# A change to a kernel

A Trainium2 kernel in raw Bass. Each change is traced through the code before it is run; then its result is given, and at the end why.

## The inputs

The reference program's inputs, by name, type and shape:

~~~text
L0_attn_x: float32 [16, 512, 256]
L0_attn_w_q: float32 [16, 256]
L0_attn_b_q: float32 [16]
L0_attn_w_k: float32 [16, 256]
L0_attn_b_k: float32 [16]
L0_ffn_weight: float32 [256, 256]
L1_attn_qkv_w: float32 [256, 768]
L1_attn_c1: float32 []
L1_attn_c2: float32 []
L1_attn_conv1_w: float32 [4, 1, 3]
L1_attn_gn_g: float32 [4]
L1_attn_gn_b: float32 [4]
L1_attn_conv2_w: float32 [1, 4, 3]
L1_attn_conv2_b: float32 [1]
L1_attn_ch_w1: float32 [256, 64]
L1_attn_ch_b1: float32 [64]
L1_attn_ch_w2: float32 [64, 256]
L1_attn_ch_b2: float32 [256]
L1_attn_proj_w: float32 [256, 256]
L1_attn_proj_b: float32 [256]
L1_ffn_shared_w1: float32 [512, 256]
L1_ffn_shared_w2: float32 [256, 512]
L1_ffn_expert_w1: float32 [8, 512, 256]
L1_ffn_expert_w2: float32 [8, 256, 512]
L1_ffn_router_w: float32 [8, 256]
L1_ffn_ln_gamma: float32 [256]
L1_ffn_ln_beta: float32 [256]
~~~

## The kernel

This version passes the check below. Parts that the changes do not touch are left out, as marked.

~~~python
import numpy as np
import concourse.bass as bass
from concourse import mybir
from contextlib import ExitStack
F32 = mybir.dt.float32
F32R = mybir.dt.float32r
F16 = mybir.dt.float16
BF16 = mybir.dt.bfloat16
I32 = mybir.dt.int32
ALU = mybir.AluOpType
ACT = mybir.ActivationFunctionType
AX = mybir.AxisListType
P = 128
B, SEQ, D = 16, 512, 256
TOK = B * SEQ
NT = SEQ // P
NTILE = TOK // P
DC = D // P
QK = 16
RED = D // 4
FF = 512
FC = FF // P
NE = 8
# ... lines 24 to 38 left out
assert NEARLY <= -(-(BEARLY * SEQ - NE * (SLOT - 1)) // SLOT)
# ... lines 40 to 43 left out
LN_EPS = 1e-5
# ... lines 45 to 51 left out
T_UP = 2.0 ** 10
OFF = [P * sum(NT - i for i in range(k)) for k in range(NT + 1)]
# ... lines 54 to 60 stand in the diff
    "gnb": 1, "gup": FC, "gsilu": FC, "gSh": 1, "gSl": 1, "gdown": NGT, "gy": 1, "gx": 1,
    "gn": NGT,
}
def at(name, b, i=0):
    return PER[name] * b + i + 1
# ... lines 66 to 68 left out
def program(nc, t, ctx):
    pe, act, dve, pool, sp = nc.tensor, nc.scalar, nc.vector, nc.gpsimd, nc.sync
    here = [-(-nc.sbuf_base // 64) * 64]
    def sb(name, shape, dt=F32):
        size = 4 if dt in (F32, F32R, I32) else 2
        for d in shape[1:]:
            size *= d
        at_ = here[0]
        here[0] = -(-(at_ + size) // 32) * 32
        assert here[0] <= nc.sbuf_usable_end, (name, here[0])
        return nc.alloc_sbuf_tensor_at(name, list(shape), dt, offset=at_, align_bytes=32)
    def ring(name, n, shape, dt=F32):
        return [sb(f"{name}{i}", shape, dt) for i in range(n)]
    banks = [ctx.enter_context(nc.psum_tensor(f"bank{i}", [P, BANK], F32)) for i in range(8)]
    hrec = nc.dram_tensor("hrec", [ROWS, HREC], F16)
    rrec = nc.dram_tensor("rrec", [ROWS, RREC], F32)
    ident = sb("ident", [P, P])
    ident16 = sb("ident16", [P, P], F16)
# ... lines 87 to 92 left out
    before = sb("before", [P, P], BF16)
# ... lines 94 to 101 left out
    wqk = sb("wqk", [P, DC, P])
    bqk = sb("bqk", [P, 1])
# ... lines 104 to 120 left out
    WCh = sb("WCh", [P, DC, 2 * D], F16)
    WCl = sb("WCl", [P, DC, 2 * D], F16)
    wvT = sb("wvT", [P, DC, D])
    RW3 = sb("RW3", [P, DC, 3, NE], BF16)
    E1T = sb("E1T", [P, NE + 1, DC, FF], F16)
    E2T = sb("E2T", [P, NE + 1, FC, D], F16)
    e1s = sb("e1s", [P, NE + 1, FC])
    e1b = sb("e1b", [P, NE + 1, FC])
    bet16 = sb("bet16", [P, DC, 2], F16)
# ... lines 130 to 150 left out
    NM = ring("NM", 2, [P, NT], F32R)
    RI = ring("RI", 2, [P, NT])
    bst = ring("bst", 4, [P, NT, 6])
    mv = ring("mv", 4, [P, NT, 2])
    rstd = ring("rstd", 4, [P, NT])
# ... lines 156 to 161 stand in the diff
    SUMS = ring("SUMS", 2, [P, DC])
    R1 = sb("R1", [RED, 1])
    CHW = sb("CHW", [P, DC])
    QS = ring("QS", 2, [P, GC, 6])
    WT = ring("WT", 2, [P, GB, NT])
    OH = sb("OH", [P, NTILE, NE], BF16)
    GATE = sb("GATE", [P, NTILE])
    ACC = ring("ACC", 2, [P, NE], BF16)
# ... lines 170 to 173 left out
    pos = ring("pos", 2, [P, NT], I32)
# ... lines 175 to 183 left out
    Gid = ring("Gid", NGI, [P, NGT], I32)
# ... lines 185 to 203 left out
    epsx = sb("epsx", [P, GB * CH * NT])
    X2, x2_at = [], []
# ... lines 206 to 215 stand in the diff
    Sl = sb("Sl", [P, FC, SEQ], F16)
    R = ring("R", 2, [P, NT, RREC])
# ... lines 218 to 224 left out
    e2v0 = sb("e2v0", [P, 2, DC * FF], F16)
# ... lines 226 to 230 left out
    hpad0 = sb("hpad0", [P, HREC], F16)
# ... lines 232 to 239 left out
    ev = sb("ev", [P, 2, DC * FF], F16)
# ... lines 241 to 243 left out
    XT = sb("XT", [P, DC, SEQ])
    Qs = sb("Qs", [P, SEQ], F32R)
    Ks = sb("Ks", [P, SEQ], F32R)
    PT = ring("PT", 2, [P, OFF[NT]])
    X = ring("X", 2, [P, NT, D + 1])
    X1 = sb("X1", [P, NT, D])
    T1h = sb("T1h", [P, DC, SEQ], F32R)
    T1l = sb("T1l", [P, DC, SEQ], F32R)
    U = ring("U", NU // 2, [P, NT, D])
    u_late = here[0]
    U += [sb(f"U{i}", [P, NT, D]) for i in range(NU // 2, NU)]
    TTh = sb("TTh", [P, DC, SEQ], F16)
    TTl = sb("TTl", [P, DC, SEQ], F16)
    PS = sb("PS", [P, DC, D])
    Mh = sb("Mh", [P, DC, D], F16)
    Ml = sb("Ml", [P, DC, D], F16)
    front_end = here[0]
    here[0] = front
    G_r = ring("G_r", NGR, [P, NGT, RREC])
    G_T = ring("G_T", NGH, [P, 2, DC, SLOT], F16)
    G_y = ring("G_y", NGY, [P, NGT, D])
    G_S = ring("G_S", 2, [P, FC, SLOT])
    assert here[0] <= u_late
    here[0] = u_late
    G_S.append(sb("G_S2", [P, FC, SLOT]))
    split = [sb(f"split{i}", [P, 2, FC, SLOT], F16) for i in range(1)]
    hpad = sb("hpad", [P, HREC], F16)
# ... lines 271 to 274 left out
    for i in (3, 2, 1):
        here[0] = x2_at[i]
        split.insert(0, sb(f"split{i}", [P, 2, FC, SLOT], F16))
# ... lines 278 to 284 stand in the diff
    q1_end = sb("q1_end", [P, NE])
# ... lines 286 to 316 left out
    names = (
# ... lines 318 to 324 stand in the diff
    xv = t["x"].rearrange("(b j p) d -> b p j d", j=NT, p=P)
    xTv = t["xT"].rearrange("(c p) (b n) -> b p c n", p=P, n=SEQ)
# ... lines 327 to 339 left out
    first = [(wqk[:], t["wqk"].rearrange("(c p) m -> p c m", p=P), "wqk"), (bqk[:], t["bqk"], "bqk"),
             (w0[:], t["w0"].rearrange("(c p) i -> p c i", p=P), "w0l"),
# ... lines 342 to 364 left out
    def sp_program():
        def htr(b):
            if not 0 <= b < B:
                return
# ... lines 369 to 377 stand in the diff
            if b >= 2:
# ... lines 379 to 424 left out
        def maxima(b):
            if not NROW <= b < B:
                return
            with nc.allow_non_contiguous_dma(reason="a column of each tile into one row"):
                for j in range(NT):
                    sp.wait_ge(s["max"], at("max", b, j))
                    sp.dma_start(Qs[96:97, j * P:(j + 1) * P].bitcast(F32), NM[b % 2][:, j:j + 1].bitcast(F32)).then_inc(s["nmd"], 16)
        sp.dma_start(wqk[:], first[0][1]).then_inc(s["wqk"], 16)
# ... lines 433 to 494 left out
        def rload(w):
# ... lines 496 to 505 left out
            if w >= NGR:
                sp.wait_ge(s["gx"], at("gx", w - NGR))
                sp.wait_ge(s["veg"], w - NGR + 1)
# ... lines 509 to 562 left out
    def pe_program():
# ... lines 564 to 591 left out
        def scoreT(b, k):
            if not 0 <= b < B:
                return
            if b < NROW:
                pe.wait_ge(s["nmr"], at("nmr", b))
            else:
                pe.wait_ge(s["nmd"], 16 * NT * (b - NROW + 1))
            if k >= 2:
                pe.wait_ge(s["exp"], at("exp", b, k - 2))
# ... lines 601 to 603 left out
        def pv(b, i):
# ... lines 605 to 608 left out
            pe.wait_ge(s["exp"], at("exp", b, i + 2 if i < 2 else 3))
# ... lines 610 to 616 left out
        def x1T(b, c):
# ... lines 618 to 623 left out
            pe.wait_ge(s["x1c"], at("x1c", b, 3))
# ... lines 625 to 642 left out
        def x2T(b, c):
# ... lines 644 to 647 left out
            pe.wait_ge(s["x2s"], at("x2s", b, 3))
# ... lines 649 to 651 left out
        def gate1(b):
# ... lines 653 to 656 left out
            pe.wait_ge(s["TTh"], at("TTh", b, 1))
# ... lines 658 to 662 left out
        def gate2(b):
            if not 0 <= b < B:
                return
            pe.wait_ge(s["gate_r"], at("gate_r", b))
# ... lines 667 to 691 left out
        def fuse(b):
            if not 0 <= b < B:
                return
            pe.wait_ge(s["PS"], at("PS", b))
# ... lines 696 to 756 left out
            pe.matmul(banks[2][:, 0:GB], ones_m[:], o_s[:], start=True, stop=True).then_inc(s["osum"], 1)
# ... lines 758 to 764 stand in the diff
                pe.wait_ge(s["y"], at("y", b - 1, 3))
            else:
                pe.wait_ge(s["place"], at("place", b - 1, 0))
# ... lines 768 to 774 stand in the diff
            if not 0 <= b < B:
# ... lines 776 to 782 stand in the diff
                pe.wait_ge(s["place"], at("place", last_router, 0))
# ... lines 784 to 788 left out
                    pe.wait_ge(s["y"], at("y", b - 1, 3))
# ... lines 790 to 796 stand in the diff
                return
# ... lines 798 to 844 left out
        def rest_gate():
# ... lines 846 to 850 left out
            last.then_inc(s["csum"], 1)
# ... lines 852 to 911 left out
        def guard_bias(w):
# ... lines 913 to 922 left out
            last.then_inc(s["bias"], 1)
# ... lines 924 to 1382 left out
    def act_program():
        def qk(b):
# ... lines 1385 to 1389 left out
            act.activation(Qs[0:64, :], banks[0][0:64, :], ACT.Identity, bias=bqk[0:64, :])
            act.activation(Ks[0:64, :], banks[0][64:128, :], ACT.Identity, bias=bqk[64:128, :])
            act.activation(Qs[64:128, :], banks[0][0:64, :], ACT.Identity, bias=bqk[0:64, :]).then_inc(s["qkhi"], 1)
        def exp(b, k):
# ... lines 1394 to 1398 left out
            act.activation(PT[b % 2][:, OFF[k]:OFF[k + 1]], banks[(1, 0)[k % 2]][:, 0:(NT - k) * P], ACT.Exp).then_inc(s["exp"], 1)
        def nmr_(b):
# ... lines 1401 to 1403 left out
            act.activation(Qs[96:97, :], banks[0][0:1, :], ACT.Copy).then_inc(s["nmr"], 1)
# ... lines 1405 to 1412 stand in the diff
            act.wait_ge(s["x2"], at("x2", b, j // 2))
            if b * NT + j >= 2:
                act.wait_ge(s["sq2"], NT * b + j - 1)
            if b >= 2 and j == 0:
                act.wait_ge(s["ve1"], b - 1)
            act.activation(junk2[:, j % 2, :], X2[b % NX2][:, j, :], ACT.Square, scale=D ** -0.5 / T_UP,
                           accum_out=SQ2[b % 2][:, j:j + 1]).then_inc(s["sq2"], 1)
        def x2s(b, j):
            if not 0 <= b < B:
                return
            if j == 0:
                act.wait_ge(s["rs1"], b + 1)
                act.wait_ge(s["sq2"], at("sq2", b, 3))
            x = X2[b % NX2][:, j, :]
            act.activation(x, x, ACT.Copy, scale=R2[b % 2][:, j:j + 1]).then_inc(s["x2s"], 1)
        def sq3(b, j):
# ... lines 1429 to 1431 left out
            if b * NT + j >= 2:
                act.wait_ge(s["sq3"], NT * b + j - 1)
            if b >= 2 and j == 0:
                act.wait_ge(s["ve2"], b - 1)
            act.activation(junk3[:, j % 2, :], X2[b % NX2][:, j, :], ACT.Square, scale=D ** -0.5,
                           accum_out=SQ3[b % 2][:, j:j + 1]).then_inc(s["sq3"], 1)
        def T1h_(b, c):
# ... lines 1439 to 1443 left out
            act.activation(T1h[:, c, :], banks[3][:], ACT.Copy).then_inc(s["T1h"], 1)
        def TTh_(b, c):
# ... lines 1446 to 1452 left out
            act.activation(TTh[:, c, :], banks[3][:], ACT.Copy, accum_out=SUMS[b % 2][:, c:c + 1]).then_inc(s["TTh"], 1)
        def gate_r(b):
# ... lines 1455 to 1459 left out
            act.activation(R1[:], banks[4][0:RED, 0:1], ACT.Relu, bias=cb1[:], scale=1.0 / (SEQ * T_UP)).then_inc(s["gate_r"], 1)
        def gexp(b):
# ... lines 1462 to 1464 left out
            act.activation(CHW[:], CHW[:], ACT.Exp, scale=-1.0).then_inc(s["gexp"], 1)
        def PS_(b):
# ... lines 1467 to 1473 left out
            act.activation(PS[:, 0, :], pw[:, 0, :], ACT.Copy, scale=CHW[:, 0:1])
            act.activation(PS[:, 1, :], pw[:, 1, :], ACT.Copy, scale=CHW[:, 1:2]).then_inc(s["PS"], 1)
        def Mh_(b):
# ... lines 1477 to 1481 left out
            act.activation(Mh[:, :, 0:D], banks[4][:].rearrange("p (m n) -> p m n", m=DC), ACT.Copy).then_inc(s["Mh"], 1)
# ... lines 1483 to 1489 left out
        def oexp(g):
# ... lines 1491 to 1493 left out
            act.activation(o_e[:], o_e[:], ACT.Exp, scale=-1.0).then_inc(s["oexp"], 1)
# ... lines 1495 to 1499 left out
        def hh(b):
            if not 0 <= b < B:
                return
# ... lines 1503 to 1509 stand in the diff
        def rexp(b):
# ... lines 1511 to 1513 left out
            act.activation(r_lg[:], r_lg[:], ACT.Exp, scale=hdn[:]).then_inc(s["rexp"], 1)
        def silu(b, f):
# ... lines 1516 to 1520 left out
            act.activation(S[f % 2][:], banks[(7, 6)[f % 2]][:], ACT.Silu, bias=e1b[:, NE, f:f + 1],
                           scale=e1s[:, NE, f:f + 1]).then_inc(s["silu"], 1)
        def Sh_(b, f):
# ... lines 1524 to 1528 left out
            act.activation(Sh[:, f, :], S[f % 2][:], ACT.Copy, scale=sdn[:, 0:1]).then_inc(s["Sh"], 1)
        def map_r0(q):
# ... lines 1531 to 1533 left out
            for c in range(FC):
                last = act.activation(e1n[:, c, :], e1n[:, c, :], ACT.Identity, bias=rne[:, 0:1], scale=esr[:, 0, c:c + 1])
            last.then_inc(s["eround0"], 1)
        def map_r1(q):
# ... lines 1538 to 1541 left out
            for c in range(DC):
                last = act.activation(w[:, c, :], w[:, c, :], ACT.Identity, bias=rne[:, 0:1], scale=esr[:, 1, c:c + 1])
            last.then_inc(s["eround1"], 1)
        def map_E0(q):
# ... lines 1546 to 1548 left out
            b16 = banks[6 if q < 2 else 2][:].bitcast(F16)
            act.activation(E1T[:, expert(q), :, :], b16.rearrange("p (c m) -> p c m", m=FF), ACT.Copy).then_inc(s["ET0"], 1)
# ... lines 1551 to 1581 left out
        act.dma_start(bqk[:], first[1][1]).then_inc(s["bqk"], 16)
        act.dma_start(w0[:], first[2][1]).then_inc(s["w0l"], 16)
# ... lines 1584 to 1588 left out
        def gsilu(w, i):
# ... lines 1590 to 1611 left out
            for ff in (f0, f0 + 1):
                o = (ff - f0) * SLOT
                for a, b, e in [(0, SLOT, expert_of[w, 0])] if w < NF else [(j * P, (j + 1) * P, expert_of[w, j]) for j in range(NGT)]:
                    last = act.activation(G_S[w % NGS][:, ff, a:b], bk[:, o + a:o + b], ACT.Silu, bias=e1b[:, e, ff], scale=e1s[:, e, ff])
                last.then_inc(s["gsilu"], 1)
        def gSh(w):
# ... lines 1618 to 1627 left out
            act.activation(G_Sh[w % NGB], G_S[w % NGS][:], ACT.Copy, scale=sdn[:, 1:2]).then_inc(s["gSh"], 1)
        def gn(w, j):
# ... lines 1630 to 1633 left out
            act.activation(yj, yj, ACT.Identity, bias=gnb4[w % 4][:, j:j + 1], scale=rstd[w % 4][:, j:j + 1]).then_inc(s["gn"], 1)
# ... lines 1635 to 1638 left out
        exp(0, 0)
        exp(0, 1)
        exp(0, 2)
        exp(0, 3)
        map_r1(0)
        x1c(0, 0)
        x1c(0, 1)
        x1c(0, 2)
        qk(1)
# ... lines 1648 to 1655 stand in the diff
        sq2(0, 1)
        nmr_(1)
        sq2(0, 2)
        sq2(0, 3)
        exp(1, 0)
        exp(1, 1)
        exp(1, 2)
        exp(1, 3)
        x2s(0, 0)
        x2s(0, 1)
        x2s(0, 2)
        x2s(0, 3)
        TTh_(0, 0)
        TTh_(0, 1)
        x1c(1, 0)
        x1c(1, 1)
        x1c(1, 2)
        gate_r(0)
        map_r1(1)
        gexp(0)
# ... lines 1676 to 1683 stand in the diff
        exp(2, 0)
        sq2(1, 0)
        exp(2, 1)
        exp(2, 2)
        exp(2, 3)
        sq2(1, 1)
        sq2(1, 2)
        sq2(1, 3)
        map_E1(1)
        x2s(1, 0)
        x2s(1, 1)
        x2s(1, 2)
        x2s(1, 3)
        TTh_(1, 0)
        x1c(2, 0)
        x1c(2, 1)
        x1c(2, 2)
        TTh_(1, 1)
        U_(0, 0)
        x1c(2, 3)
# ... lines 1704 to 1712 stand in the diff
        sq2(2, 1)
# ... lines 1714 to 1716 left out
        sq2(2, 2)
        sq2(2, 3)
        exp(3, 0)
        x2s(2, 0)
        x2s(2, 1)
        x2s(2, 2)
        exp(3, 1)
        exp(3, 2)
        x2s(2, 3)
        exp(3, 3)
# ... lines 1727 to 1732 left out
        gate_r(2)
        sq3(0, 0)
        sq3(0, 1)
        sq3(0, 2)
        x1c(3, 0)
        gexp(2)
        for g in range(0, 6):
            sq3(2 * g, 3)
            qk(2 * g + 4)
            x1c(2 * g + 3, 1)
            PS_(2 * g + 2)
            x1c(2 * g + 3, 2)
# ... lines 1745 to 1752 stand in the diff
            exp(2 * g + 4, 0)
            exp(2 * g + 4, 1)
            sq3(2 * g + 1, 0)
            exp(2 * g + 4, 2)
            sq2(2 * g + 3, 0)
            sq2(2 * g + 3, 1)
            exp(2 * g + 4, 3)
            rexp(2 * g)
            silu(2 * g, 0)
            sq2(2 * g + 3, 2)
            sq2(2 * g + 3, 3)
# ... lines 1764 to 1767 left out
            x2s(2 * g + 3, 0)
            x2s(2 * g + 3, 1)
            x2s(2 * g + 3, 2)
            silu(2 * g, 2)
            x2s(2 * g + 3, 3)
# ... lines 1773 to 1776 left out
            sq3(2 * g + 1, 1)
            U_(2 * g + 2, 0)
            x1c(2 * g + 4, 0)
            sq3(2 * g + 1, 2)
            sq3(2 * g + 1, 3)
            TTh_(2 * g + 3, 1)
            U_(2 * g + 2, 1)
            gate_r(2 * g + 3)
            hh(2 * g + 1)
            x1c(2 * g + 4, 1)
# ... lines 1787 to 1796 stand in the diff
            Sh_(2 * g + 1, 0)
            silu(2 * g + 1, 1)
            sq2(2 * g + 4, 1)
            sq2(2 * g + 4, 2)
            sq2(2 * g + 4, 3)
            Sh_(2 * g + 1, 1)
            Mh_(2 * g + 3)
            x2s(2 * g + 4, 0)
            silu(2 * g + 1, 2)
            x2s(2 * g + 4, 1)
            x2s(2 * g + 4, 2)
            silu(2 * g + 1, 3)
            exp(2 * g + 5, 0)
            x2s(2 * g + 4, 3)
            exp(2 * g + 5, 1)
            exp(2 * g + 5, 2)
            exp(2 * g + 5, 3)
# ... lines 1814 to 1822 left out
            x1c(2 * g + 5, 0)
            gate_r(2 * g + 4)
            sq3(2 * g + 2, 0)
            sq3(2 * g + 2, 1)
            sq3(2 * g + 2, 2)
            gexp(2 * g + 4)
        x1c(15, 1)
        sq3(12, 3)
        x1c(15, 2)
        x1c(15, 3)
        sq3(13, 0)
# ... lines 1834 to 1844 stand in the diff
        Mh_(14)
        Sh_(12, 0)
        sq2(15, 0)
        map_E1(8)
        sq2(15, 1)
        silu(12, 1)
        sq2(15, 2)
        sq2(15, 3)
# ... lines 1853 to 1856 left out
        x2s(15, 0)
        x2s(15, 1)
        silu(12, 3)
        x2s(15, 2)
        Sh_(12, 3)
        x2s(15, 3)
# ... lines 1863 to 1866 left out
        gate_r(15)
        hh(13)
        gexp(15)
# ... lines 1870 to 1979 left out
        for w in range(WLOOP, NG + 7):
            gSh(w - 4)
            gsilu(w - 3, 0)
            gn(w - 7, 1)
# ... lines 1984 to 2004 stand in the diff
            dve.wait_ge(s["sq2"], at("sq2", b, 3))
            dve.wait_ge(s["ve0"], b + 1)
            if b >= 1:
                dve.wait_ge(s["rs1"], b)
            dve.tensor_tensor(rstd[1][:], SQ2[b % 2][:], rstd[0][:], ALU.add).then_inc(s["ve1"], 1)
        def ve2(b):
            if not 0 <= b < B:
                return
            dve.wait_ge(s["sq3"], at("sq3", b, 3))
            if b >= 2:
                dve.wait_ge(s["rs2"], b - 1)
            dve.tensor_scalar(V3[b % 2][:, 0], SQ3[b % 2][:], 1.0 + LN_EPS, LN_EPS * LN_EPS * T_UP ** 2, ALU.mult, ALU.add)
            dve.tensor_scalar(V3[b % 2][:, 1], SQ3[b % 2][:], LN_EPS * T_UP ** 2, None, ALU.add).then_inc(s["ve2"], 1)
        def qklo(b):
            if not 0 <= b < B:
                return
            dve.wait_ge(s["qkhi"], at("qkhi", b))
            dve.scalar_tensor_tensor(Qs[32:64, :], banks[0][32:64, :], bqk[32:64, :], Qs[32:64, :].bitcast(F32), ALU.add, ALU.subtract)
            dve.scalar_tensor_tensor(Ks[64:96, :], banks[0][64:96, :], bqk[64:96, :], Ks[0:32, :].bitcast(F32),
                                     ALU.add, ALU.subtract).then_inc(s["qklo"], 1)
# ... lines 2025 to 2039 left out
        def x1(b, i):
            if not 0 <= b < B:
                return
            dve.wait_ge(s["rinv"], at("rinv", b, i))
# ... lines 2044 to 2058 stand in the diff
            dve.wait_ge(s["T1h"], at("T1h", b, c))
            dve.tensor_tensor(T1l[:, c, :], banks[3][:], T1h[:, c, :].bitcast(F32), ALU.subtract).then_inc(s["T1l"], 1)
        def x2(b, i):
# ... lines 2062 to 2064 left out
            dve.wait_ge(s["x1c"], at("x1c", b, 2 * i + 1))
# ... lines 2066 to 2069 left out
            dve.scalar_tensor_tensor(X2[b % NX2][:, o, :].rearrange("p j d -> p (j d)"), banks[3][:], sc0[:],
                                     X1[:, o, :].rearrange("p j d -> p (j d)"), ALU.mult, ALU.add).then_inc(s["x2"], 1)
# ... lines 2072 to 2079 left out
        def TTl_(b, c):
            if not 0 <= b < B:
                return
            dve.wait_ge(s["TTh"], at("TTh", b, c))
            dve.tensor_tensor(TTl[:, c, :], banks[3][:], TTh[:, c, :], ALU.subtract).then_inc(s["TTl"], 1)
        def qks(b, j):
# ... lines 2086 to 2091 left out
            dve.bn_stats(QS[g % 2][:, col, :], banks[(5, 5, 4, 5)[j]][:]).then_inc(s["qks"], 1)
        def chw(b, k):
            if not 0 <= b < B:
                return
            if k == 0:
                dve.wait_ge(s["gate2"], at("gate2", b))
                if b >= 1:
                    dve.wait_ge(s["PS"], at("PS", b - 1))
# ... lines 2100 to 2103 left out
            elif k == 2:
                dve.wait_ge(s["gexp"], at("gexp", b))
# ... lines 2106 to 2110 left out
        def Ml_(b):
            if not 0 <= b < B:
                return
            dve.wait_ge(s["Mh"], at("Mh", b))
            dve.tensor_tensor(Ml[:, :, 0:D], banks[4][:].rearrange("p (m n) -> p m n", m=DC), Mh[:, :, 0:D],
                              ALU.subtract).then_inc(s["Ml"], 1)
# ... lines 2117 to 2126 left out
        def hg(b, j):
            if not 0 <= b < B:
                return
            if j == 0:
                dve.wait_ge(s["rs2"], b + 1)
# ... lines 2132 to 2167 left out
        def Sl_(b, f):
# ... lines 2169 to 2171 left out
            dve.scalar_tensor_tensor(Sl[:, f, :], S[f % 2][:], sdn[:, 0:1], Sh[:, f, :], ALU.mult, ALU.subtract).then_inc(s["Sl"], 1)
# ... lines 2173 to 2193 left out
        def rg(b):
# ... lines 2195 to 2197 left out
            dve.wait_ge(s["rs2"], b + 1)
# ... lines 2199 to 2481 left out
        def guard(w, k):
# ... lines 2483 to 2505 left out
            elif k == 8:
                dve.wait_ge(s["bias"], w + 1)
# ... lines 2508 to 2512 left out
        def scale(k):
# ... lines 2514 to 2555 left out
        def rest(k):
# ... lines 2557 to 2560 left out
            if k == 0:
                dve.wait_ge(s["w0l"], 16)
# ... lines 2563 to 2608 left out
            elif k == 21:
                dve.wait_ge(s["csum"], 1)
# ... lines 2611 to 2661 left out
        dve.memset(rpad0[:, D:D + 1], LN_EPS).then_inc(s["vset"], 1)
# ... lines 2663 to 2670 left out
        dve.wait_ge(s["wqk"], 16)
        dve.tensor_scalar(wqk[:, :, 0:64], wqk[:, :, 0:64], QK ** -0.5, None, ALU.mult).then_inc(s["vset"], 1)
        dve.wait_ge(s["bqk"], 16)
        dve.tensor_scalar(bqk[0:64, :], bqk[0:64, :], QK ** -0.5, None, ALU.mult).then_inc(s["vset"], 1)
# ... lines 2675 to 2705 left out
        def gbn(w, j):
# ... lines 2707 to 2709 left out
            dve.bn_stats(bst[w % 4][:, j, :], G_y[w % NGY][:, j, :]).then_inc(s["bng"], 1)
        def gmv(w, j):
            if not 0 <= w < NG:
                return
            dve.wait_ge(s["bng"], NGT * w + j + 1)
            dve.bn_aggr(mv[w % 4][:, j, :], bst[w % 4][:, j, :]).then_inc(s["mvg"], 1)
        def gve(w):
            if not 0 <= w < NG:
                return
            dve.wait_ge(s["mvg"], NGT * (w + 1))
            if w >= 4:
                dve.wait_ge(s["gn"], at("gn", w - 4, NGT - 1))
            dve.tensor_tensor(rstd[w % 4][:, 0:NGT], mv[w % 4][:, 0:NGT, 1], G_r[w % NGR][:, :, D], ALU.add).then_inc(s["veg"], 1)
        def gnb_(w):
            if not 0 <= w < NG:
                return
            dve.wait_ge(s["rsg"], w + 1)
            dve.scalar_tensor_tensor(gnb4[w % 4][:], mv[w % 4][:, 0:NGT, 0], -1.0, rstd[w % 4][:, 0:NGT], ALU.mult, ALU.mult).then_inc(s["gnb"], 1)
        def gSl(w):
# ... lines 2729 to 2731 left out
            dve.scalar_tensor_tensor(G_Sl[w % NGB], G_S[w % NGS][:], sdn[:, 1:2], G_Sh[w % NGB], ALU.mult, ALU.subtract).then_inc(s["gSl"], 1)
# ... lines 2733 to 2747 left out
        scale(5)
        max_(0, 0)
        rest(5)
        scale(6)
        max_(0, 1)
        scale(7)
        max_(0, 2)
        scale(8)
        rest(6)
        scale(9)
# ... lines 2758 to 2760 left out
        scale(10)
        rest(9)
        scale(11)
# ... lines 2764 to 2766 left out
        scale(12)
        rest(11)
        map1(0, 1)
        scale(13)
        rest(12)
        map1(0, 2)
        scale(14)
        rest(13)
        scale(15)
        rest(14)
        rinv(0, 0)
        scale(16)
# ... lines 2779 to 2785 left out
        rest(19)
# ... lines 2787 to 2820 stand in the diff
        rest(40)
# ... lines 2822 to 2839 left out
        map0(1, 2)
        x2(0, 0)
        max_(1, 2)
        max_(1, 3)
        ve0(0)
        x2(0, 1)
        map0(1, 3)
        map0(1, 4)
        ve1(0)
        rinv(1, 0)
        rinv(1, 1)
# ... lines 2851 to 2876 stand in the diff
        ve0(1)
        chw(0, 2)
        qks(0, 1)
        qklo(2)
        chw(0, 3)
# ... lines 2882 to 2888 left out
        x2(1, 0)
        Ml_(0)
        qks(0, 3)
        x2(1, 1)
        ve1(1)
        guard(0, 0)
        rinv(2, 0)
# ... lines 2896 to 2918 stand in the diff
        T1l_(2, 0)
# ... lines 2920 to 2951 left out
        ve0(2)
        ve1(2)
# ... lines 2954 to 2972 left out
        ode(0, 21)
# ... lines 2974 to 2992 stand in the diff
        x3(0, 2)
        map0(2, 6)
# ... lines 2995 to 3006 stand in the diff
        qklo(4)
# ... lines 3008 to 3028 left out
        router(0, 2)
        router(0, 3)
        router(0, 4)
        router(0, 5)
        ve0(3)
        router(0, 6)
        x2(3, 1)
        place(0, 0)
        rinv(4, 0)
        x1(4, 0)
        Ml_(2)
        ve1(3)
        qks(2, 3)
        x3(1, 1)
        Sl_(0, 0)
        rinv(4, 1)
        x3(1, 2)
# ... lines 3046 to 3059 stand in the diff
        ve2(1)
# ... lines 3061 to 3067 stand in the diff
        TTl_(3, 1)
        hg(1, 0)
# ... lines 3070 to 3080 stand in the diff
        chw(3, 0)
        map0(3, 2)
        T1l_(4, 0)
        chw(3, 1)
        chw(3, 2)
        router(1, 0)
        router(1, 1)
        ve0(4)
        chw(3, 3)
        router(1, 2)
        rg(0)
        router(1, 3)
        router(1, 4)
# ... lines 3094 to 3113 left out
        ode(1, 5)
        place(1, 2)
        ode(1, 6)
        ode(1, 7)
        max_(5, 3)
        ve1(4)
        Sl_(1, 0)
        ode(1, 8)
        Sl_(1, 1)
        ode(1, 9)
# ... lines 3124 to 3139 left out
        for g in range(1, 6):
# ... lines 3141 to 3148 left out
            x1(2 * g + 3, 1)
            ode(g, 21)
# ... lines 3151 to 3180 stand in the diff
            router(2 * g - 1, 7)
            qklo(2 * g + 4)
# ... lines 3183 to 3207 left out
            router(2 * g, 1)
            router(2 * g, 2)
            router(2 * g, 3)
            router(2 * g, 4)
            router(2 * g, 5)
            ve0(2 * g + 3)
            router(2 * g, 6)
            x2(2 * g + 3, 1)
            place(2 * g, 0)
            r(2 * g - 1, 0)
            rinv(2 * g + 4, 0)
            x1(2 * g + 4, 0)
            Ml_(2 * g + 2)
            ve1(2 * g + 3)
            qks(2 * g + 2, 3)
            x3(2 * g + 1, 1)
            Sl_(2 * g, 0)
            rinv(2 * g + 4, 1)
            x3(2 * g + 1, 2)
# ... lines 3227 to 3241 stand in the diff
            ve2(2 * g + 1)
# ... lines 3243 to 3249 stand in the diff
            TTl_(2 * g + 3, 1)
            hg(2 * g + 1, 0)
# ... lines 3252 to 3262 stand in the diff
            chw(2 * g + 3, 0)
            map0(g + 3, 2)
            T1l_(2 * g + 4, 0)
            chw(2 * g + 3, 1)
            chw(2 * g + 3, 2)
            router(2 * g + 1, 0)
            router(2 * g + 1, 1)
            ve0(2 * g + 4)
            chw(2 * g + 3, 3)
            router(2 * g + 1, 2)
            rg(2 * g)
            router(2 * g + 1, 3)
            router(2 * g + 1, 4)
# ... lines 3276 to 3295 left out
            ode(g + 1, 5)
            place(2 * g + 1, 2)
            ode(g + 1, 6)
            ode(g + 1, 7)
            max_(2 * g + 5, 3)
            ve1(2 * g + 4)
            Sl_(2 * g + 1, 0)
            ode(g + 1, 8)
            Sl_(2 * g + 1, 1)
            ode(g + 1, 9)
# ... lines 3306 to 3331 left out
        ode(6, 21)
# ... lines 3333 to 3363 stand in the diff
        hg(12, 2)
# ... lines 3365 to 3368 left out
        qks(14, 0)
        y(11, 1)
        x3(13, 3)
        chw(14, 3)
        ve0(15)
        y(11, 2)
        T1l_(15, 0)
        y(11, 3)
        qks(14, 1)
# ... lines 3378 to 3398 left out
        router(12, 7)
        ve2(13)
        x2(15, 1)
        Sl_(12, 0)
        ve1(15)
        early(2)
        early(3)
        early(4)
# ... lines 3407 to 3700 left out
    def pool_program():
        def power1(b):
            if not 0 <= b < B:
                return
            pool.wait_ge(s["ve1"], b + 1)
            if b >= 2:
                pool.wait_ge(s["x2s"], at("x2s", b - 2, 3))
            pool.tensor_tensor(R2[b % 2][:], rstd[1][:], mhalf[:, 0:NT], ALU.pow).then_inc(s["rs1"], 1)
        def power2(b):
            if not 0 <= b < B:
                return
            pool.wait_ge(s["ve2"], b + 1)
# ... lines 3713 to 3715 left out
            pool.tensor_tensor(R3[b % 4][:].rearrange("p k j -> p (k j)"), V3[b % 2][:].rearrange("p k j -> p (k j)"), mhalf[:],
                               ALU.pow).then_inc(s["rs2"], 1)
# ... lines 3718 to 3722 left out
        def hl(b):
# ... lines 3724 to 3726 left out
            pool.tensor_tensor(HN[b % 2][:, :, 1, :], HG[:], HN[b % 2][:, :, 0, :], ALU.subtract).then_inc(s["hl"], 1)
        def hid(b):
# ... lines 3729 to 3735 left out
            pool.iota(R[b % 2][:, :, D + 1].bitcast(I32), pattern=[[P, NT]], base=b * SEQ, channel_multiplier=1).then_inc(s["hid"], 1)
        def hsc(b, j):
# ... lines 3738 to 3742 left out
            pool.indirect_dma_start(hrec[:], bass.IndirectOffsetOnAxis(pos[b % 2][:, j:j + 1], 0),
                                    HN[b % 2][:, j].rearrange("p x d -> p (x d)"), None).then_inc(s[f"hrec{b % 2}"], 16)
# ... lines 3745 to 3796 left out
        def gpower(w):
            if not 0 <= w < NG:
                return
            pool.wait_ge(s["veg"], w + 1)
            r_ = rstd[w % 4][:, 0:NGT]
            pool.tensor_tensor(r_, r_, mhalf[:, 0:NGT], ALU.pow).then_inc(s["rsg"], 1)
# ... lines 3803 to 3972 left out
def kernel(**inputs):
# ... lines 3974 to 3977 left out
    wqk = np.zeros((D, 4, 32), x.dtype)
    bqk = np.zeros((4, 32, 1), x.dtype)
# ... lines 3980 to 3982 left out
        bqk[s, rows, 0] = a["L0_attn_" + b]
# ... lines 3984 to 4004 left out
~~~

## The check

Each version is built for the chip and then run in the instruction-level simulator with its race detector on. The run must end, and the outputs must be finite and agree with the reference within bounds. A version can fail by a data race, a semaphore race, a deadlock, NaN or inf, wrong values, a read of memory that it has not written, or a refusal by the build. The simulator fills memory that was never written with NaN and refuses most reads of bytes that still belong to an earlier tile.

## Change 1, to the kernel above

~~~diff
--- before.py
+++ after.py
@@ -54,7 +54,7 @@
 PER = {
     "proj": 1, "score": NT, "scoreT": NT, "pv": NT, "x1T": DC, "ffn": 2, "x2T": DC, "gate1": 1, "gate2": 1, "dqk": NT,
     "fuse": 1, "u": 2, "nmrow": 1, "logits": 1, "up": FC, "down": 2,
-    "qkhi": 1, "exp": NT, "T1h": DC, "TTh": DC, "nmr": 1, "x1c": NT, "sq2": NT, "x2s": NT, "sq3": NT, "gate_r": 1, "gexp": 1, "PS": 1, "Mh": 1,
+    "qkhi": 1, "exp": NT, "T1h": DC, "TTh": DC, "nmr": 1, "x1c": NT, "sq1": NT, "sq2": NT, "x2s": NT, "sq3": NT, "gate_r": 1, "gexp": 1, "PS": 1, "Mh": 1,
     "U": 2, "hg": NT, "hh": 1, "hl": 1, "rexp": 1, "silu": FC, "Sh": FC,
     "qklo": 1, "max": NT, "rinv": NT, "x1": NT, "T1l": DC, "x2": 2, "x2p": 1, "TTl": DC,
     "qks": NT, "chw": 4, "Ml": 1, "x3": NT, "Sl": FC, "y": NT, "r": 2, "rg": 1, "rout": 8, "acc": 2, "rank": 1, "place": 3, "hid": 1,
@@ -156,6 +156,8 @@
     R2 = ring("R2", 2, [P, NT])
     V3 = ring("V3", 2, [P, 2, NT])
     R3 = ring("R3", 4, [P, 2, NT])
+    SM1 = ring("SM1", 2, [P, NT])
+    SQ1 = ring("SQ1", 2, [P, NT])
     SQ2 = ring("SQ2", 2, [P, NT])
     SQ3 = ring("SQ3", 2, [P, NT])
     gnb4 = ring("gnb4", 4, [P, NGT])
@@ -206,10 +208,11 @@
     for i in range(NX2):
         x2_at.append(here[0])
         X2.append(sb(f"X2{i}", [P, NT, D]))
+    junk1 = sb("junk1", [P, 2, D], BF16)
     junk2 = sb("junk2", [P, 2, D], BF16)
     junk3 = sb("junk3", [P, 2, D], BF16)
     late_start = here[0]
-    HT = [sb("HT0", [P, 2, DC, SEQ], F16)]
+    HT = [sb("HT0", [P, NT, 2, DC, P], F16)]
     HN = ring("HN", 2, [P, NT, 2, D], F16)
     S = ring("S", 2, [P, SEQ])
     Sh = sb("Sh", [P, FC, SEQ], F16)
@@ -278,7 +281,7 @@
         assert here[0] <= x2_at[i + 1]
     G_Sh, G_Sl = [h[:, 0] for h in split], [h[:, 1] for h in split]
     here[0] = front_end
-    HT.append(sb("HT1", [P, 2, DC, SEQ], F16))
+    HT.append(sb("HT1", [P, NT, 2, DC, P], F16))
     HG = sb("HG", [P, NT, D])
     q1_ni = sb("q1_ni", [P, NE], I32)
     q1_fi = sb("q1_fi", [P, NE], I32)
@@ -318,7 +321,7 @@
         "X0 X1 XT wall small tiny zero hrec0 hrec1 rrec0 rrec1 e0n e1n gath0 gath1 gath2 gath3 gath4 gath5 gath6 gath7 gatr0 gatr1 gatr2 gatr3 gatr4 hpads rpads hTd0 hTd1 gid out0 out1 out2 out3 "
         "const pset vset rest w0sum w0T W0T m0 m1 eround0 eround1 et0 et1 ET0 ET1 dgm e2s guard smaxT sbound "
         "ode nb gn1 gn2 nb2 osum gnr oexp oexp2 "
-        "nmd bn0 bng mv0 mvg ve0 ve1 ve2 veg rs1 rs2 rsg csum bias padrow wqk bqk w0l "
+        "nmd bng mvg ve0 ve1 ve2 veg rs1 rs2 rsg csum bias padrow wqk bqk w0l "
         "early sort mixed wsc wscT wscB mscB "
     ).split() + list(PER)
     s = {n: ctx.enter_context(nc.semaphore(n)) for n in names}
@@ -369,9 +372,8 @@
             sp.wait_ge(s["hl"], at("hl", b))
             if b >= 2:
                 sp.wait_ge(s["up"], at("up", b - 2, 3))
-            for j in range(NT):
-                sp.dma_start_transpose(HT[b % 2][:].rearrange("p x c n -> p (x c) n")[:, :, j * P:(j + 1) * P],
-                                       HN[b % 2][:, j].rearrange("p x d -> p (x d)")).then_inc(s[f"hTd{b % 2}"], 16)
+            sp.dma_start_transpose(HT[b % 2][:].rearrange("p j x c n -> p (j x c) n"),
+                                   HN[b % 2][:].rearrange("p j x d -> p (j x d)")).then_inc(s[f"hTd{b % 2}"], 16)
         def load_x(b):
             if not 0 <= b < B:
                 return
@@ -758,7 +760,7 @@
         def logits(b):
             if not 0 <= b < B:
                 return
-            pe.wait_ge(s[f"hTd{b % 2}"], 16 * NT * (b // 2 + 1))
+            pe.wait_ge(s[f"hTd{b % 2}"], 16 * (b // 2 + 1))
             if b == 0:
                 pe.wait_ge(s["guard"], 10)
             elif b < B - 1:
@@ -768,7 +770,7 @@
             W3 = 4 * NE
             for j in range(NT):
                 for k, (x, c) in enumerate([(x, c) for x in range(2) for c in range(DC)]):
-                    last = pe.matmul(banks[6][:, j * W3:j * W3 + 3 * NE], HT[b % 2][:, x, c, j * P:(j + 1) * P],
+                    last = pe.matmul(banks[6][:, j * W3:j * W3 + 3 * NE], HT[b % 2][:, j, x, c, :],
                               RW3[:, c].rearrange("p k e -> p (k e)"), start=k == 0, stop=k == 3)
             last.then_inc(s["logits"], 1)
         def up(b, f):
@@ -776,7 +778,7 @@
                 return
             last_router = B - 1 if b >= B - 2 else b
             if f == 0:
-                pe.wait_ge(s[f"hTd{b % 2}"], 16 * NT * (b // 2 + 1))
+                pe.wait_ge(s[f"hTd{b % 2}"], 16 * (b // 2 + 1))
                 if b >= 1:
                     pe.wait_ge(s["y"], at("y", b - 1, 1))
             elif f == 1:
@@ -790,7 +792,7 @@
             else:
                 pe.wait_ge(s["silu"], at("silu", b, f - 2))
             for k, (x, c) in enumerate([(x, c) for x in range(2) for c in range(DC)]):
-                last = pe.matmul(banks[(7, 6)[f % 2]][:], E1T[:, NE, c, f * P:(f + 1) * P], HT[b % 2][:, x, c, :], start=k == 0, stop=k == 3)
+                last = pe.matmul(banks[(7, 6)[f % 2]][:], E1T[:, NE, c, f * P:(f + 1) * P], HT[b % 2][:, :, x, c, :], start=k == 0, stop=k == 3)
             last.then_inc(s["up"], 1)
         def down(b, i):
             if not 0 <= b < B:
@@ -1405,8 +1407,17 @@
         def x1c(b, j):
             if not 0 <= b < B:
                 return
-            act.wait_ge(s["mv0"], NT * b + j + 1)
-            act.activation(X1[:, j, :], X1[:, j, :], ACT.Identity, bias=mv[0][:, j, 0:1], scale=-1.0).then_inc(s["x1c"], 1)
+            act.wait_ge(s["x1"], at("x1", b, j))
+            act.activation(X1[:, j, :], X1[:, j, :], ACT.Identity, bias=SM1[b % 2][:, j:j + 1], scale=-float(D)).then_inc(s["x1c"], 1)
+        def sq1(b, j):
+            if not 0 <= b < B:
+                return
+            act.wait_ge(s["x1c"], at("x1c", b, j))
+            if b * NT + j >= 2:
+                act.wait_ge(s["sq1"], NT * b + j - 1)
+            if b >= 2 and j == 0:
+                act.wait_ge(s["ve0"], b - 1)
+            act.activation(junk1[:, j % 2, :], X1[:, j, :], ACT.Square, scale=D ** -0.5, accum_out=SQ1[b % 2][:, j:j + 1]).then_inc(s["sq1"], 1)
         def sq2(b, j):
             if not 0 <= b < B:
                 return
@@ -1503,7 +1514,7 @@
             act.wait_ge(s["hg"], at("hg", b, 3))
             if b >= 2:
                 act.wait_ge(s[f"hrec{b % 2}"], 16 * NT * (b // 2))
-                act.wait_ge(s[f"hTd{b % 2}"], 16 * NT * (b // 2))
+                act.wait_ge(s[f"hTd{b % 2}"], 16 * (b // 2))
             else:
                 act.wait_ge(s["guard"], 10)
             act.activation(HN[b % 2][:, :, 0, :], HG[:], ACT.Copy).then_inc(s["hh"], 1)
@@ -1648,8 +1659,12 @@
         x1c(0, 3)
         map_E0(0)
         T1h_(0, 0)
+        sq1(0, 0)
+        sq1(0, 1)
         map_s(0)
         T1h_(0, 1)
+        sq1(0, 2)
+        sq1(0, 3)
         map_E1(0)
         map_r0(1)
         sq2(0, 0)
@@ -1676,8 +1691,12 @@
         x1c(1, 3)
         qk(2)
         T1h_(1, 0)
+        sq1(1, 0)
+        sq1(1, 1)
         PS_(0)
         T1h_(1, 1)
+        sq1(1, 2)
+        sq1(1, 3)
         map_E0(1)
         nmr_(2)
         Mh_(0)
@@ -1704,9 +1723,13 @@
         U_(0, 1)
         map_s(1)
         T1h_(2, 0)
+        sq1(2, 0)
+        sq1(2, 1)
         gate_r(1)
         qk(3)
         T1h_(2, 1)
+        sq1(2, 2)
+        sq1(2, 3)
         gexp(1)
         PS_(1)
         sq2(2, 0)
@@ -1745,8 +1768,12 @@
             x1c(2 * g + 3, 3)
             hh(2 * g)
             T1h_(2 * g + 3, 0)
+            sq1(2 * g + 3, 0)
+            sq1(2 * g + 3, 1)
             map_r1(g + 2)
             T1h_(2 * g + 3, 1)
+            sq1(2 * g + 3, 2)
+            sq1(2 * g + 3, 3)
             map_E0(g + 2)
             Mh_(2 * g + 2)
             map_E1(g + 2)
@@ -1787,10 +1814,14 @@
             x1c(2 * g + 4, 2)
             x1c(2 * g + 4, 3)
             T1h_(2 * g + 4, 0)
+            sq1(2 * g + 4, 0)
+            sq1(2 * g + 4, 1)
             gexp(2 * g + 3)
             qk(2 * g + 5)
             PS_(2 * g + 3)
             T1h_(2 * g + 4, 1)
+            sq1(2 * g + 4, 2)
+            sq1(2 * g + 4, 3)
             map_r0(g + 3)
             silu(2 * g + 1, 0)
             sq2(2 * g + 4, 0)
@@ -1834,11 +1865,15 @@
         sq3(13, 1)
         sq3(13, 2)
         T1h_(15, 0)
+        sq1(15, 0)
+        sq1(15, 1)
         hh(12)
         PS_(14)
         map_E0(8)
         sq3(13, 3)
         T1h_(15, 1)
+        sq1(15, 2)
+        sq1(15, 3)
         map_r1(8)
         rexp(12)
         silu(12, 0)
@@ -1984,21 +2019,13 @@
             gsilu(w - 3, 1)
             gn(w - 6, 0)
     def dve_program():
-        def mv_(b, j):
-            if not 0 <= b < B:
-                return
-            dve.wait_ge(s["bn0"], NT * b + j + 1)
-            if b >= 1:
-                dve.wait_ge(s["ve0"], b)
-                dve.wait_ge(s["x1c"], at("x1c", b - 1, j))
-            dve.bn_aggr(mv[0][:, j, :], bst[0][:, j, :]).then_inc(s["mv0"], 1)
         def ve0(b):
             if not 0 <= b < B:
                 return
-            dve.wait_ge(s["mv0"], NT * (b + 1))
+            dve.wait_ge(s["sq1"], at("sq1", b, 3))
             if b >= 1:
                 dve.wait_ge(s["ve1"], b)
-            dve.tensor_scalar(rstd[0][:], mv[0][:, :, 1], LN_EPS / T_UP ** 2, LN_EPS * LN_EPS / T_UP ** 2, ALU.mult, ALU.add).then_inc(s["ve0"], 1)
+            dve.tensor_scalar(rstd[0][:], SQ1[b % 2][:], LN_EPS / T_UP ** 2, (D * LN_EPS / T_UP) ** 2, ALU.mult, ALU.add).then_inc(s["ve0"], 1)
         def ve1(b):
             if not 0 <= b < B:
                 return
@@ -2044,15 +2071,10 @@
             if i == 0 and b >= 1:
                 dve.wait_ge(s["x1T"], at("x1T", b - 1, 1))
                 dve.wait_ge(s["x2"], at("x2", b - 1, 1))
+            if b >= 1:
+                dve.wait_ge(s["sq1"], at("sq1", b - 1, i))
             dve.scalar_tensor_tensor(X1[:, i, :], banks[(1, 0)[i % 2]][:, 0:D], RI[b % 2][:, i:i + 1], X[b % 2][:, i, 0:D],
-                                     ALU.mult, ALU.subtract).then_inc(s["x1"], 1)
-        def bn0(b, j):
-            if not 0 <= b < B:
-                return
-            dve.wait_ge(s["x1"], at("x1", b, j))
-            if b >= 1:
-                dve.wait_ge(s["mv0"], NT * (b - 1) + j + 1)
-            dve.bn_stats(bst[0][:, j, :], X1[:, j, :]).then_inc(s["bn0"], 1)
+                                     ALU.mult, ALU.subtract, accum_out=SM1[b % 2][:, i:i + 1]).then_inc(s["x1"], 1)
         def T1l_(b, c):
             if not 0 <= b < B:
                 return
@@ -2787,34 +2809,26 @@
         map1(0, 3)
         rest(20)
         rest(21)
-        bn0(0, 0)
         rest(22)
-        mv_(0, 0)
         rest(23)
         rinv(0, 2)
         rest(24)
         x1(0, 2)
         rest(25)
-        bn0(0, 1)
         rest(26)
-        mv_(0, 1)
         rest(27)
         rinv(0, 3)
         rest(28)
         x1(0, 3)
         rest(29)
         rest(30)
-        bn0(0, 2)
         rest(31)
         rest(32)
         rest(33)
-        mv_(0, 2)
         rest(34)
-        bn0(0, 3)
         rest(35)
         rest(36)
         rest(37)
-        mv_(0, 3)
         rest(38)
         map1(0, 4)
         rest(39)
@@ -2851,26 +2865,18 @@
         x1(1, 0)
         map0(1, 5)
         x1(1, 1)
-        bn0(1, 0)
-        mv_(1, 0)
         TTl_(0, 0)
         rinv(1, 2)
         x1(1, 2)
-        bn0(1, 1)
-        bn0(1, 2)
         map0(1, 6)
-        mv_(1, 1)
         TTl_(0, 1)
-        mv_(1, 2)
         map1(1, 0)
         rinv(1, 3)
         x1(1, 3)
         map1(1, 1)
         map1(1, 2)
         chw(0, 0)
-        bn0(1, 3)
         qks(0, 0)
-        mv_(1, 3)
         chw(0, 1)
         map1(1, 3)
         map1(1, 4)
@@ -2896,23 +2902,15 @@
         x1(2, 0)
         x2p(0)
         rinv(2, 1)
-        bn0(2, 0)
         x1(2, 1)
         rinv(2, 2)
-        mv_(2, 0)
         x1(2, 2)
-        bn0(2, 1)
         map0(2, 0)
-        mv_(2, 1)
-        bn0(2, 2)
         TTl_(1, 0)
-        mv_(2, 2)
         map0(2, 1)
         rinv(2, 3)
         x1(2, 3)
-        bn0(2, 3)
         map0(2, 2)
-        mv_(2, 3)
         TTl_(1, 1)
         guard(0, 1)
         x2p(1)
@@ -2974,19 +2972,15 @@
         ode(0, 22)
         ode(0, 23)
         rinv(3, 2)
-        bn0(3, 0)
         ode(0, 24)
         map0(2, 5)
-        bn0(3, 1)
         x1(3, 2)
         TTl_(2, 1)
-        mv_(3, 0)
         guard(0, 8)
         ode(0, 25)
         rinv(3, 3)
         ode(0, 26)
         x1(3, 3)
-        bn0(3, 2)
         guard(0, 9)
         x3(0, 0)
         x3(0, 1)
@@ -2995,12 +2989,8 @@
         chw(2, 0)
         x3(0, 3)
         chw(2, 1)
-        mv_(3, 1)
         qks(2, 0)
-        bn0(3, 3)
-        mv_(3, 2)
         chw(2, 2)
-        mv_(3, 3)
         ve2(0)
         chw(2, 3)
         x2p(2)
@@ -3046,14 +3036,10 @@
         Sl_(0, 1)
         x3(1, 3)
         x1(4, 1)
-        bn0(4, 0)
-        bn0(4, 1)
-        mv_(4, 0)
         rinv(4, 2)
         place(0, 1)
         x1(4, 2)
         Sl_(0, 2)
-        bn0(4, 2)
         Sl_(0, 3)
         map0(3, 0)
         TTl_(3, 0)
@@ -3061,7 +3047,6 @@
         place(0, 2)
         rinv(4, 3)
         x1(4, 3)
-        mv_(4, 1)
         router(0, 7)
         y(0, 0)
         y(0, 1)
@@ -3070,11 +3055,8 @@
         hg(1, 1)
         hg(1, 2)
         hg(1, 3)
-        mv_(4, 2)
-        bn0(4, 3)
         y(0, 2)
         y(0, 3)
-        mv_(4, 3)
         acc(0)
         qks(3, 0)
         map0(3, 1)
@@ -3151,30 +3133,22 @@
             TTl_(2 * g + 2, 1)
             ode(g, 22)
             rinv(2 * g + 3, 2)
-            bn0(2 * g + 3, 0)
             ode(g, 23)
             x1(2 * g + 3, 2)
-            mv_(2 * g + 3, 0)
             ode(g, 24)
             Sl_(2 * g - 1, 3)
             ode(g, 25)
             rinv(2 * g + 3, 3)
-            bn0(2 * g + 3, 1)
             ode(g, 26)
             x1(2 * g + 3, 3)
             x3(2 * g, 0)
-            bn0(2 * g + 3, 2)
             x3(2 * g, 1)
             x3(2 * g, 2)
             chw(2 * g + 2, 0)
             x3(2 * g, 3)
             chw(2 * g + 2, 1)
-            mv_(2 * g + 3, 1)
             qks(2 * g + 2, 0)
-            bn0(2 * g + 3, 3)
-            mv_(2 * g + 3, 2)
             chw(2 * g + 2, 2)
-            mv_(2 * g + 3, 3)
             ve2(2 * g)
             chw(2 * g + 2, 3)
             x2p(2 * g + 2)
@@ -3227,15 +3201,11 @@
             Sl_(2 * g, 1)
             x3(2 * g + 1, 3)
             x1(2 * g + 4, 1)
-            bn0(2 * g + 4, 0)
-            bn0(2 * g + 4, 1)
-            mv_(2 * g + 4, 0)
             rinv(2 * g + 4, 2)
             place(2 * g, 1)
             r(2 * g - 1, 1)
             x1(2 * g + 4, 2)
             Sl_(2 * g, 2)
-            bn0(2 * g + 4, 2)
             Sl_(2 * g, 3)
             map0(g + 3, 0)
             TTl_(2 * g + 3, 0)
@@ -3243,7 +3213,6 @@
             place(2 * g, 2)
             rinv(2 * g + 4, 3)
             x1(2 * g + 4, 3)
-            mv_(2 * g + 4, 1)
             router(2 * g, 7)
             y(2 * g, 0)
             y(2 * g, 1)
@@ -3252,11 +3221,8 @@
             hg(2 * g + 1, 1)
             hg(2 * g + 1, 2)
             hg(2 * g + 1, 3)
-            mv_(2 * g + 4, 2)
-            bn0(2 * g + 4, 3)
             y(2 * g, 2)
             y(2 * g, 3)
-            mv_(2 * g + 4, 3)
             acc(2 * g)
             qks(2 * g + 3, 0)
             map0(g + 3, 1)
@@ -3333,31 +3299,23 @@
         TTl_(14, 1)
         ode(6, 22)
         rinv(15, 2)
-        bn0(15, 0)
         ode(6, 23)
         x1(15, 2)
-        mv_(15, 0)
         ode(6, 24)
         Sl_(11, 3)
         ode(6, 25)
         rinv(15, 3)
-        bn0(15, 1)
         ode(6, 26)
         x1(15, 3)
         x3(12, 0)
-        bn0(15, 2)
         x3(12, 1)
         x3(12, 2)
         chw(14, 0)
         x3(12, 3)
         chw(14, 1)
-        mv_(15, 1)
         x3(13, 0)
         x3(13, 1)
-        mv_(15, 2)
-        bn0(15, 3)
         ve2(12)
-        mv_(15, 3)
         router(11, 7)
         hg(12, 0)
         hg(12, 1)
~~~

### Trace

1. The diff, hunk by hunk.
- `PER` gains `"sq1": NT`, so a semaphore of that name comes through `list(PER)`.
- `SM1` and `SQ1` are new rings of 2, `[P, NT]` F32.
- `junk1` is added (`[P, 2, D]` BF16). HT0 and HT1 become `[P, NT, 2, DC, P]`.
- Semaphores `bn0` and `mv0` go.
- SP: one transpose per b replaces four, so `hTd` rises 16 per b.
- PE: `logits` and `up` wait `16 * (b // 2 + 1)` and index HT in the new layout.
- ACT: `x1c` waits on `x1`, with bias `SM1` and scale `-D`. `sq1` is new. `hh` has a new hTd count.
- ACT order: `sq1` calls follow each `T1h_`.
- DVE: `mv_` and `bn0` go. `ve0` waits on `sq1` and reads `SQ1`. `x1` waits on `sq1(b-1, i)` and accumulates into `SM1`.
- DVE order: all `bn0` and `mv_` calls are deleted, while the `ve0` calls keep their places.

2. Space. SM1 and SQ1 take four 32-byte slots, 128 B. junk1 takes 2*256*2 = 1024 B. The HT size is unchanged: 4*2*2*128*2 = 4096 B, equal to 2*2*512*2. The growth is 1152 B; the total cannot be formed from the printed lines.

3. Does the merged transpose put elements where the readers look? HN column j*512 + x*256 + c*128 + p goes to block (j x c), row p. The output view `p (j x c) n` has 4*2*2 = 16 blocks of 128. `logits` reads `[:, j, x, c, :]` and `up` reads `[:, :, x, c, :]`, which is 4 runs of 128 tokens in order, 512 columns. The operands are fp16, the destination is SBUF, the partitions are 128 and the issuer is SP, all of which the Trainium skill's DMA page allows for a transpose. The layout is consistent.

4. Do the hTd counts agree? For parity 0, b=0 gives 16, b=2 gives 32 and b=14 gives 128. `logits(0)` waits 16, `logits(2)` waits 32 and `logits(14)` waits 16*8 = 128. `hh(2)` waits 16*1, the transfer of b=0. The printed waits agree.

5. Is the arithmetic right? `x1` leaves the negated sum X1n, and SM1 is meant to be its row sum, D*mean. `x1c` gives D*mean - D*X1n, which is D times the old value. The printed `x2` adds `X1` to `banks[3] * sc0`; with a linear ffn both parts scale by D (its body is left out). SQ1 is D^2*var. The `ve0` constant `(D * LN_EPS / T_UP) ** 2` carries D^2, and SQ2 carries D^2 too. R2 therefore shrinks by D and X2*R2 is unchanged. The Trainium skill does not say how an accumulator behaves with a final subtract; nothing printed contradicts a sum.

6. Are the buffers reused safely?
- SM1[b%2] column i is rewritten by `x1(b, i)` after `sq1(b-1, i)`. That follows `x1c(b-1, i)` on ACT's strict FIFO and its semaphore wait, and so `x1c(b-2, i)`.
- X1 column i is read last by x1T, x2 and sq1 of b-1, and all three are waited.
- junk1: the call numbered n = 4b+j waits for count n-1, so call n-2 has finished.
- SQ1[b%2]: the call at j == 0 waits for ve0 >= b-1, so `ve0(b-2)` has read.

These accesses are closed.

7. Did the deleted blocks carry waits that others needed? `bn0` made DVE wait for `x1(b, j)`. RI[b%2] is rewritten by `rinv(b, i)` while `x1(b-2, i)` reads it. `x1(b-1, i)` now waits for `sq1(b-2, i)`, which came after ACT saw `x1(b-2, i)`. The order survives.

8. Can the new waits be met in queue order? For b=0, DVE runs `x2(0, 0)`, `max_(1, 2)`, `max_(1, 3)`, `ve0(0)`. ACT runs `T1h_(0, 1)`, `sq1(0, 2)`, `sq1(0, 3)`. `x2(0, 0)` already needs the ffn result and hence T1h of both chunks, so ACT is just before those sq1 calls. `ve0(0)` needs `at("sq1", 0, 3)` = 4 and gets it.

9. For b=1, `ve0(1)` waits for `at("sq1", 1, 3)` = 4*1 + 3 + 1 = 8. The ACT order is: `x1c(1, 3)`, `qk(2)`, `T1h_(1, 0)`, `sq1(1, 0)`, `sq1(1, 1)`, `PS_(0)`, `T1h_(1, 1)`, `sq1(1, 2)`, `sq1(1, 3)`. When ACT stands at `PS_(0)` the count is 6. Counts 7 and 8 come only behind `PS_(0)`.

10. What does `PS_(0)` need? It reads `CHW[:, 0:1]` and `CHW[:, 1:2]` as scales. CHW is exponentiated in place by `gexp(0)` with scale -1.0. `chw(b, 2)` then waits for gexp, and PER gives chw four parts, so the gate value is finished by DVE parts 2 and 3. The wait inside `PS_` (1467 to 1473) is left out, but the scales it reads are produced by those parts, and the passing code must order it behind them.

11. Where does DVE issue those parts? The unchanged lines read `ve0(1)`, `chw(0, 2)`, `qks(0, 1)`, `qklo(2)`, `chw(0, 3)`. Both parts stand behind `ve0(1)`. The cycle is: `ve0(1)` on DVE waits for sq1 >= 8; `sq1(1, 3)` on ACT stands behind `PS_(0)`; `PS_(0)` waits for chw of b=0; that chw stands behind `ve0(1)`. The PSUM page of the Trainium skill gives ScalarE and VectorE strict FIFO queues, so neither can pass its blocked head. Before the change `ve0(1)` waited on mv0, which DVE's own earlier `mv_(1, 3)` fed once `x1` was done; no ACT call behind `PS_(0)` was involved.

12. Could another route free it? Only `sq1` increments the sq1 semaphore, once per call. `chw(0, 2)` and `chw(0, 3)` appear nowhere earlier in the printed DVE order. `gexp(0)` precedes on ACT and is not the obstacle. The cycle holds.

13. Later positions. In the loop `ve0(2g+3)` stands after several routers, with chw(2g+2, 3) already issued; `ve0(2g+4)` stands after `chw(2g+3, 2)` but before `chw(2g+3, 3)`, while ACT puts `PS_(2g+3)` ahead of `sq1(2g+4, 2)`. The same knot recurs there, from g=0.

14. Weighing. The layout, counts, arithmetic and buffer reuse stand up. The stall at `ve0(1)` depends on no timing, because both queue orders are fixed. The only unseen link is the exact wait of `PS_`, strongly implied by its data. The forecast is a hang early in the run, before any output is complete.

Verdict before the run: it deadlocks (chance of passing: 4 in 100).

### Result

The version deadlocked.

~~~text
DeadlockException: Deadlock detected!
simulate(): machine quiescent with 18 timeline(s) still parked — deadlock:
  Core 0: ACT waits for DVE, DVE waits for ACT.
  Core 0: ACT is stuck at I-10800 (EventSemaphore, just before kernel.py:1485): chw (Sem233) is 2 and must be >= 4. DVE I-15590 (TensorScalarPtr, kernel.py:2128) would add 1, but comes 2 instructions after I-15587, where DVE is stuck; 61 more instructions would add to it.
  Core 0: DVE is stuck at I-15587 (EventSemaphore, just before kernel.py:2028): sq1 (Sem209) is 6 and must be >= 8. ACT I-10807 (Activation, kernel.py:1420) would add 1, but comes 5 instructions after I-10800, where ACT is stuck; 57 more instructions would add to it.
  Core 0: PL is stuck at I-20459 (TensorTensor, kernel.py:3666): ve
~~~

## Trying a fix

Step 11 names it: ACT, in `PS_(0)`, sees chw at 2 of 4; DVE, in `ve0(1)`, sees sq1 at 6 of 8. Each `ve0` belongs beside its `ve1`, whose sq2 wait lies behind sq1; `ve0(15)` also precedes `T1l_(15, 0)`. The message is cut at PL.

~~~diff
--- before.py
+++ after.py
@@ -2881,5 +2881,4 @@
         map1(1, 3)
         map1(1, 4)
-        ve0(1)
         chw(0, 2)
         qks(0, 1)
@@ -2897,4 +2896,5 @@
         qks(0, 3)
         x2(1, 1)
+        ve0(1)
         ve1(1)
         guard(0, 0)
@@ -3021,5 +3021,4 @@
         router(0, 4)
         router(0, 5)
-        ve0(3)
         router(0, 6)
         x2(3, 1)
@@ -3028,4 +3027,5 @@
         x1(4, 0)
         Ml_(2)
+        ve0(3)
         ve1(3)
         qks(2, 3)
@@ -3068,5 +3068,4 @@
         router(1, 0)
         router(1, 1)
-        ve0(4)
         chw(3, 3)
         router(1, 2)
@@ -3099,4 +3098,5 @@
         ode(1, 7)
         max_(5, 3)
+        ve0(4)
         ve1(4)
         Sl_(1, 0)
@@ -3185,5 +3185,4 @@
             router(2 * g, 4)
             router(2 * g, 5)
-            ve0(2 * g + 3)
             router(2 * g, 6)
             x2(2 * g + 3, 1)
@@ -3193,4 +3192,5 @@
             x1(2 * g + 4, 0)
             Ml_(2 * g + 2)
+            ve0(2 * g + 3)
             ve1(2 * g + 3)
             qks(2 * g + 2, 3)
@@ -3234,5 +3234,4 @@
             router(2 * g + 1, 0)
             router(2 * g + 1, 1)
-            ve0(2 * g + 4)
             chw(2 * g + 3, 3)
             router(2 * g + 1, 2)
@@ -3265,4 +3264,5 @@
             ode(g + 1, 7)
             max_(2 * g + 5, 3)
+            ve0(2 * g + 4)
             ve1(2 * g + 4)
             Sl_(2 * g + 1, 0)
@@ -3329,5 +3329,4 @@
         x3(13, 3)
         chw(14, 3)
-        ve0(15)
         y(11, 2)
         T1l_(15, 0)
@@ -3359,4 +3358,5 @@
         x2(15, 1)
         Sl_(12, 0)
+        ve0(15)
         ve1(15)
         early(2)
~~~

On ACT each `sq1(b, 3)` precedes `sq2(b, 3)`, for which `ve1(b)` already waits, so `ve0(b)` directly before it adds no new kind of stall. `sq1(b + 2, 0)` needs `ve0(b)`, which still precedes `x1(b + 2, 0)` on DVE. No count or buffer changes. The remaining risk is a second fault that the early stop hid, in the merged transpose or in the sum that `accum_out` leaves after a subtract. Chance of passing: 77 in 100.

The patched version passed the check.

The patch cures the stall and keeps the change. The run confirms the moves as a set, but no hunk alone; the patched version was not run on a chip. Moving `ve0(3)` and `ve0(2 * g + 3)` may not be needed, because no printed line shows a knot there. That `ve0(15)` blocks ACT by standing before `T1l_(15, 0)` rests on left-out lines of `x1T`. The moves give up the early issue of `ve0`.

## Why change 1 failed

The deciding rule is that ScalarE and VectorE each take their queue strictly in order, and two queue heads that wait on work behind each other never move. The Trainium skill's PSUM page states strict FIFO for ScalarE and VectorE. Before the change, `ve0(1)` waited on `mv0`, raised by DVE's own earlier `mv_` calls, which needed no ACT call behind `PS_(0)`. A chip would hang too.

The trace in hindsight. The forecast was right. Step 11 decided it, together with the count in step 9.

Step 10 rested on the left-out wait of `PS_`, inferred from the scales read out of `CHW`, and the result confirms it. Step 8 used left-out lines for the ffn link of `x2(0, 0)`. `ve0(0)` had passed, since DVE got as far as `ve0(1)`, and the patched version leaves `ve0(0)` where it was.

Step 13's second knot, at `ve0(2g+4)`, was not reached. The patched version no longer has it. The layout, counts and scaling of steps 3 to 6 stand unchanged in the patched version, which passed.

To carry over. When a wait on one in-order engine is switched to a semaphore raised by another, list what stands ahead of the raising instruction there, and check that none of it needs work queued behind the wait.
